# A change to a kernel

A Trainium2 kernel in raw Bass for eight cores. Each change is traced through the code before it is run; then its result is given, and at the end why.

## The inputs

From the reference program:

~~~python
kernel_name = 'mk_conv_preact_d4_conv_nhwc256_r4_4f69e1'
~~~

The reference program's inputs, by name, type and shape, before any split over the cores:

~~~text
x: float32 [2, 64, 64, 64]
L0_conv_kernel: float32 [3, 3, 2, 32, 64]
L0_conv_bias: float32 [64]
L1_conv_W: float32 [64, 64]
L2_conv_W: float32 [64, 64]
L3_conv_W_in: float32 [256, 64]
L3_conv_conv_w: float32 [128, 1, 4]
L3_conv_conv_b: float32 [128]
L3_conv_W_out: float32 [64, 128]
~~~

## The kernel

This version passes the check below. Parts that the changes do not touch are left out, as marked.

~~~python
from contextlib import ExitStack
import concourse.bass as bass
from concourse import mybir
F32 = mybir.dt.float32
F16 = mybir.dt.float16
U32 = mybir.dt.uint32
ALU = mybir.AluOpType
ACT = mybir.ActivationFunctionType
CORES = 8
B, IMG, C = 2, 64, 64
SHARES = CORES // B
T = IMG * IMG
HALVES = 2
HC = HALVES * C
HT = T // HALVES
HROWS = IMG // HALVES
QT = T // SHARES
SEAMS = SHARES
CTX = C // 2
LAYERS = 2
BANK = 512
CHUNKS = HT // BANK
TILES = T // 128
HTILES = HT // 128
DI = 128
TAPS = 4
GN_EPS = 1e-5
SIM_EPS = 1e-12
XN_SCALE = 256.0
P_SCALE = 2.0 ** 14
RELU_SCALE = P_SCALE ** 0.5 / XN_SCALE ** 2
T_SCALE = 16.0
EXPONENT = 0x7F800000
STEP_TILES = 4
GROUPS = T // BANK
PCOLS = STEP_TILES * BANK
COLUMNS = 2
QUAD = 32
QUADS = 128 // QUAD
LATER_GROUPS = {2: (6, 7, 4, 5), 4: (7, 6), 6: ()}
def blocks_in_order():
    order = []
    for g in range(0, GROUPS, COLUMNS):
        own = range(g, g + COLUMNS)
        inner = [(a, q) for a in own for q in own if q <= a]
        if g:
            inner.sort(key=lambda block: block[0] == block[1])
            order += inner + [(a, q) for a in LATER_GROUPS[g] for q in own]
        else:
            order += [(a, q) for q in own for a in range(q, CHUNKS)]
            order += [(a, q) for a in range(CHUNKS, GROUPS) for q in own]
    return order
BLOCKS = blocks_in_order()
STEPS = len(BLOCKS)
QUARTERED = [step for step, (a, g) in enumerate(BLOCKS) if a == g and COLUMNS <= g < GROUPS - COLUMNS]
TURNED = [step for step, (a, g) in enumerate(BLOCKS) if a != g or step in QUARTERED]
HALF_BANK = BANK // 2
HALF_TILES = STEP_TILES // 2
QUARTER = HALF_TILES * HALF_BANK
QUARTERED_COLS = PCOLS - QUARTER
AHEAD, MORE_AHEAD = 2, 3
TURN_LAG = 2
R_SLOTS, P_SLOTS, Q_SLOTS, TURN_SLOTS = 3, 4, 3, 4
PAIRS = (0, 2)
PARTIALS = [(0, a) for a in range(COLUMNS, GROUPS)] + [(2, 6), (2, 7), (4, 7)]
Y_BANKS = (4, 5, 4, 5, 6, 7, 4, 5)
Z_BANKS = (6, 7, 6, 7, 6, 7, 6, 7, 5)
def is_turned(step):
    return step in TURNED
def columns_of(step, tile):
    return HALF_BANK if step in QUARTERED and tile < HALF_TILES else BANK
def tiles_of(weights, step, e):
    if step not in QUARTERED:
        return weights[:, e * 2 * BANK:(e + 1) * 2 * BANK].rearrange("p (z c n) -> p z c n", z=HALF_TILES, c=2)
    if e == 0:
        return weights[:, 0:QUARTER].rearrange("p (z c n) -> p z c n", z=HALF_TILES, c=1)
    return weights[:, QUARTER:QUARTERED_COLS].rearrange("p (c z n) -> p z c n", z=HALF_TILES, c=2)
def made_cols(step):
    return slice(0, QUARTERED_COLS if step in QUARTERED else PCOLS)
def turned_before(step):
    return sum(k < step for k in TURNED)
def similar_until(step):
    return min(step + AHEAD + (step >= MORE_AHEAD), STEPS - 1) + 1
def squared_by_dve(step):
    return step == 0
def steps_done(kind, layer, step, others=False):
    return sum((kind(i) != others) * (layer + (i <= step)) for i in range(STEPS))
def partial_of(step):
    a, g = BLOCKS[step]
    first = g - g % COLUMNS
    return PARTIALS.index((first, a)) if (first, a) in PARTIALS else None
def sum_order():
    order = []
    for step in range(STEPS + TURN_LAG):
        if is_turned(step - TURN_LAG):
            a, g = BLOCKS[step - TURN_LAG]
            n = partial_of(step - TURN_LAG)
            order.append(("turned", step - TURN_LAG, ("y", a) if n is None else ("z", n)))
        if step < STEPS:
            order.append(("direct", step, ("y", BLOCKS[step][1])))
    return order
SUMS = sum_order()
FIRST_SUM = {to: (kind, step) for kind, step, to in reversed(SUMS)}
LAST_SUM = {to: (kind, step) for kind, step, to in SUMS}
EMPTIED = [[] for _ in range(STEPS)]
for kind, step, to in SUMS:
    if LAST_SUM[to] == (kind, step):
        EMPTIED[min(step + (TURN_LAG if kind == "turned" else 0) + 1, STEPS - 1)].append(to)
def group_of(to):
    return PARTIALS[to[1]][1] if to[0] == "z" else to[1]
LAST_TO = ("y", GROUPS - 1)
LAST_BANKS = (Y_BANKS[GROUPS - 1], PAIRS[0])
LAST_ADDED = {group_of(to): to for added in EMPTIED for to in added}
def bank_of(to):
    return (Z_BANKS if to[0] == "z" else Y_BANKS)[to[1]]
def bank_user_before(to):
    earlier = [other for other in FIRST_SUM if bank_of(other) == bank_of(to) and
               SUMS.index((*FIRST_SUM[other], other)) < SUMS.index((*FIRST_SUM[to], to))]
    return max(earlier, key=lambda other: SUMS.index((*FIRST_SUM[other], other)), default=None)
FIRST_KEYS = {a: step for step, (a, g) in reversed(list(enumerate(BLOCKS)))}
FIRST_QUERIES = {g: step for step, (a, g) in reversed(list(enumerate(BLOCKS)))}
NORMED = (3, 2, 0, 1)
VALUES_ORDER = (3, 2, 0, 1)
SQUARED_BY_ACT = (slice(0, BANK), slice(BANK, 2 * BANK), slice(2 * BANK, 2 * BANK + BANK // 2))
SQUARED_BY_DVE = (slice(3 * BANK, HT), slice(2 * BANK + BANK // 2, 3 * BANK))
LOW_AHEAD_OF_POOL = 2
SPREAD_BANKS = (4, 5)
VBATCH = 4
VALUE_BATCHES = HTILES // VBATCH
ROWS = BANK // IMG
LEAD = TAPS
STRIP_ROWS = HROWS + 2
TAP_ROWS = {0: 0, 2: CTX, 1: 2 * CTX}
CENTRE_ROW = 3 * CTX
NORM_PACK = 4
LAST_ROW = (HTILES // NORM_PACK - 1) * HALVES
CONST_WIDTHS = (128, HC, 128, LAST_ROW + 32, SEAMS)
START_WARM = 13
STRIPS_SHARED = 2
PLACED_WIDTHS = (3 * C, LAYERS * HC, 1)
WARM_PRODUCTS = ((0, 8), (10, 3), (6, 8), (10, 12))
OWN = 4
PIECE = QT // OWN
def half_of(h):
    return slice(h * C, (h + 1) * C)
def chunk(n):
    return slice(n * BANK, (n + 1) * BANK)
SHARED_COLS = [chunk(n) for n in range(CHUNKS - 1)] + [
    slice(HT - BANK, HT - BANK // 2), slice(HT - BANK // 2, HT)]
WITHIN_HALVES = (slice(0, BANK // 2), slice(BANK // 2, BANK))
SPARE_BANK = 5
def conv_bank(n, within):
    return SPARE_BANK if n == CHUNKS - 1 and within.start >= BANK // 2 else n
def own_piece(n):
    return slice(n * PIECE, (n + 1) * PIECE)
def strip_part(n):
    return 0 if n == 0 else n * ROWS + 2, (n + 1) * ROWS + 2
STRIP_INNER = slice(1, IMG - 1)
STRIP_EDGES = (
# ... lines 160 to 163 left out
class Chain:
    def __init__(self, eng, sem):
        self.eng, self.sem, self.n = eng, sem, 0
    def link(self, ins):
        self.n += 1
        ins.then_inc(self.sem, 1)
        self.eng.wait_ge(self.sem, self.n)
def build(nc, x, x_strips, constants, placed_weights, w_in, dw_w, dw_b, w_out, out):
    with ExitStack() as ctx:
        def sb(name, shape, dt=F32):
            return ctx.enter_context(nc.sbuf_tensor(name, shape, dt))
        def sem(name):
            return ctx.enter_context(nc.semaphore(name))
        X = sb("X", [HC, HT])
        Xn = sb("Xn", [HC, HT])
        Hn, Hsq = sb("Hn", [HC, HT]), sb("Hsq", [HC, HT])
        XS = sb("XS", [128, T], F16)
        XR = sb("XR", [128, T], F16)
        consts = sb("consts", [128, sum(CONST_WIDTHS)])
        starts = [sum(CONST_WIDTHS[:i]) for i in range(len(CONST_WIDTHS))]
        ident, quad_mean, strip_mean, tile_rows, mask = (
            consts[:, a:a + n] for a, n in zip(starts, CONST_WIDTHS))
        ones = sb("ones", [128, 128])
        placed = sb("placed", [128, sum(PLACED_WIDTHS)])
# ... lines 188 to 226 left out
        TW = sb("TW", [128, HALVES, HTILES, C])
        Rr = [sb(f"R{i}", [128, PCOLS])[:] for i in range(R_SLOTS)]
        Pp = [sb(f"P{i}", [128, PCOLS])[:] for i in range(P_SLOTS)]
        Pq = [sb(f"Pq{i}", [128, PCOLS])[:] for i in range(Q_SLOTS)]
        turned_P = sb("turned_P", [128, TURN_SLOTS, PCOLS])
        Pt = [turned_P[:, i, :] for i in range(TURN_SLOTS)]
        strips = turned_P[:].rearrange("p s n -> p (s n)")[:, 0:HALVES * STRIP_ROWS * IMG].rearrange(
            "p (h r w) -> p h r w", h=HALVES, w=IMG)
        strip = [strips[:, h] for h in range(HALVES)]
        seq = sb("seq", [2 * C, LEAD + QT])
        before = sb("before", [HC, TAPS - 1])
        Hs = sb("Hs", [2 * C, QT], F16)
        Su = [Xn[:, own_piece(n)] for n in range(OWN)]
        Sz = [Xn[:, own_piece(OWN + n)] for n in range(OWN)]
        Yg = [Hsq[:, own_piece(n)] for n in range(OWN)]
        PS = ctx.enter_context(nc.psum_tensor("PS", [128, 8, BANK], F32))
        def value_sums(v):
            return PS[:, v, :].rearrange("p (k h d) -> p h k d", h=HALVES, d=C)
        consts_loaded, placed_loaded, ssm_w_loaded = (
            sem(n) for n in ("consts_loaded", "placed_loaded", "ssm_w_loaded"))
        x_loaded = [sem(f"x_loaded{n}") for n in range(CHUNKS)]
        strip_loaded = [sem(f"strip_loaded{n}") for n in range(CHUNKS)]
        row_of_zeroed, rows_of_ready = sem("row_of_zeroed"), sem("rows_of_ready")
        ones_ready, eps_ready, seam_w_ready = sem("ones_ready"), sem("eps_ready"), sem("seam_w_ready")
        dve_step = sem("dve_step")
        wsq_ready, wnorm_ready, wstd_in, wstd_ready, wscaled_ready = (
            sem(n) for n in ("wsq_ready", "wnorm_ready", "wstd_in", "wstd_ready", "wscaled_ready"))
        wgate_ready, gate_lo_ready = sem("wgate_ready"), sem("gate_lo_ready")
        wtaps_ready, wtapsT_ready, w_last_ready = sem("wtaps_ready"), sem("wtapsT_ready"), sem("w_last_ready")
        stats_ready, gmean_ready, dev2_ready, gvar_ready, std_ready, norm_ready = (
            sem(n) for n in ("stats_ready", "gmean_ready", "dev2_ready", "gvar_ready", "std_ready", "norm_ready"))
        strip_dve_ready, strip_act_ready, conv_ready, x_updated = (
            sem(n) for n in ("strip_dve_ready", "strip_act_ready", "conv_ready", "x_updated"))
        h_ready, hsq_ready, hsq_dve_ready, n2_ready, n2max_ready, nrm_ready, inv_ready = (
            sem(n) for n in ("h_ready", "hsq_ready", "hsq_dve_ready", "n2_ready", "n2max_ready", "nrm_ready", "inv_ready"))
        bc_ready, xn_ready = sem("bc_ready"), sem("xn_ready")
        hi_ready = [sem(f"hi{h}_ready") for h in range(HALVES)]
        lo_ready = [sem(f"lo{h}_ready") for h in range(HALVES)]
        first_hi_crossed, first_lo_crossed = sem("first_hi_crossed"), sem("first_lo_crossed")
        keys_moved = [sem(f"keys{i}_moved") for i in range(CHUNKS)]
        queries_moved = [None] + [sem(f"queries{i}_moved") for i in range(1, GROUPS)]
        t_ready, tw_ready = sem("t_ready"), sem("tw_ready")
        s_ready, relu_done, sq_done, whole_ready, quads_turned, pv_done, turned_used, x_added, y_used, z_used = (
            sem(n) for n in ("s_ready", "relu_done", "sq_done", "whole_ready", "quads_turned", "pv_done", "turned_used",
                             "x_added", "y_used", "z_used"))
        last_half_summed = sem("last_half_summed")
        turned = [sem(f"turned{i}") for i in range(TURN_SLOTS)]
        def wait_squared(eng, layer, step):
            if squared_by_dve(step):
                eng.wait_ge(whole_ready, steps_done(squared_by_dve, layer, step))
            else:
                eng.wait_ge(sq_done, steps_done(squared_by_dve, layer, step, others=True))
        def nth_turned(layer, step):
            return layer * len(TURNED) + turned_before(step)
        def wait_turned(eng, n):
            eng.wait_ge(turned[n % TURN_SLOTS], 16 * QUADS * (n // TURN_SLOTS + 1))
        def wait_weights_used(eng, layer, step):
            if is_turned(step):
                eng.wait_ge(quads_turned, nth_turned(layer, step) + 1)
            eng.wait_ge(pv_done, layer * STEPS + step + 1)
        def wait_summed(eng, layer, to):
            kind, step = LAST_SUM[to]
            if kind == "turned":
                eng.wait_ge(turned_used, nth_turned(layer, step) + 1)
            else:
                eng.wait_ge(pv_done, layer * STEPS + step + 1)
        before_normed, before_ready, seq_first_ready, seq_second_ready, h_hi_ready, h_lo_ready = (
            sem(n) for n in ("before_normed", "before_ready", "seq_first_ready", "seq_second_ready", "h_hi_ready",
                             "h_lo_ready"))
        uz_ready, silu_done, gated_ready, o_ready, x_final, stored = (
            sem(n) for n in ("uz_ready", "silu_done", "gated_ready", "o_ready", "x_final", "stored"))
        block = ctx.enter_context(nc.Block())
        @block.sync
        def _(sp):
            for n in range(CHUNKS):
                sp.dma_start(X[:, chunk(n)], x[n]).then_inc(x_loaded[n], 16)
            sp.dma_start(consts[:], constants).then_inc(consts_loaded, 16)
            for n in range(CHUNKS):
                first, end = strip_part(n)
                sp.dma_start(strips[:, :, first:end, :], x_strips[:, :, first:end, :]).then_inc(strip_loaded[n], 16)
                if n == 0:
                    sp.dma_start(placed[:], placed_weights).then_inc(placed_loaded, 16)
            sp.dma_start(w_in_nat[:], w_in.rearrange("(s d) c -> d s c", s=2)).then_inc(ssm_w_loaded, 16)
            sp.dma_start(dw[:], dw_w.rearrange("d o k -> d (o k)")).then_inc(ssm_w_loaded, 16)
            sp.dma_start(dw_bias[:], dw_b.rearrange("(d o) -> d o", o=1)).then_inc(ssm_w_loaded, 16)
            sp.dma_start(w_out_nat[:], w_out).then_inc(ssm_w_loaded, 16)
            for layer in range(LAYERS):
                for i in range(1, CHUNKS):
                    own = chunk(i)
                    sp.wait_ge(lo_ready[0], layer * CHUNKS + i + 1)
                    sp.dma_start(XR[C:HC, own], XS[0:C, own]).then_inc(queries_moved[i], 16)
                    sp.dma_start(XR[0:C, own], XS[C:HC, own]).then_inc(queries_moved[i], 16)
                for i in range(CHUNKS):
                    cols = chunk(CHUNKS + i)
                    sp.wait_ge(hi_ready[1], layer * CHUNKS + i + 1)
                    sp.dma_start(XS[0:C, cols], XR[C:HC, cols]).then_inc(keys_moved[i], 16)
                    sp.wait_ge(lo_ready[1], layer * CHUNKS + i + 1)
                    sp.dma_start(XR[0:C, cols], XS[C:HC, cols]).then_inc(queries_moved[CHUNKS + i], 16)
                for step in TURNED:
                    n = nth_turned(layer, step)
                    slot = n % TURN_SLOTS
                    if n >= TURN_SLOTS:
                        sp.wait_ge(turned_used, n - TURN_SLOTS + 1)
                    sp.wait_ge(quads_turned, n + 1)
                    run = QUARTER // QUADS if step in QUARTERED else BANK
                    for q in range(QUADS):
                        sp.dma_start(Pt[slot][:, q * run:(q + 1) * run],
                                     Pq[n % Q_SLOTS][q * QUAD:(q + 1) * QUAD, 0:QUADS * run].rearrange(
                                         "r (b n) -> r b n", b=QUADS)).then_inc(turned[slot], 16)
            for n in range(OWN):
                sp.wait_ge(x_final, n + 1)
# ... lines 338 to 340 left out
        def _(pool):
# ... lines 342 to 344 left out
            for a in range(HTILES // NORM_PACK):
                view = row_of[:, a * NORM_PACK:(a + 1) * NORM_PACK, :].rearrange("r k (h c) -> r k h c", h=HALVES)
                nc.gpsimd.affine_select(out=view, in_=view, compare_op=ALU.not_equal, fill=1.0, base=-a * HALVES,
                                        pattern=[[-32, NORM_PACK], [-1, HALVES], [0, C]],
                                        channel_multiplier=1).then_inc(rows_of_ready, 1)
            pool.wait_ge(consts_loaded, 16)
            pool.wait_ge(placed_loaded, 16)
            for side, ky in enumerate((0, 2)):
                for k in range(SEAMS):
                    nc.gpsimd.tensor_tensor(conv_seam[:, side, k, :], conv_w[:, ky, :],
                                            mask[:, k:k + 1].to_broadcast([128, C]), ALU.mult).then_inc(seam_w_ready, 1)
            nc.gpsimd.tensor_tensor(w_sq[:], w_diag, w_diag, ALU.mult).then_inc(wsq_ready, 1)
            rows = half_of(1)
            for layer in range(LAYERS):
                pool.wait_ge(lo_ready[0], layer * CHUNKS + LOW_AHEAD_OF_POOL)
                for i in range(CHUNKS):
                    cols, at = chunk(i), chunk(CHUNKS + i)
                    pool.wait_ge(xn_ready, layer * CHUNKS + i + 1)
                    one = ones[rows, 0:1].to_broadcast([C, BANK])
                    nc.gpsimd.tensor_tensor(XR[rows, at], Xn[rows, cols], one, ALU.mult).then_inc(hi_ready[1], 1)
                    pool.wait_ge(hi_ready[1], layer * CHUNKS + i + 1)
                    nc.gpsimd.tensor_tensor(XS[rows, at], Xn[rows, cols], XR[rows, at], ALU.subtract).then_inc(
                        lo_ready[1], 1)
            other = half_of(1)
            pool.wait_ge(norm_ready, LAYERS + 2)
            nc.gpsimd.tensor_scalar(before[other, :], X[other, HT - (TAPS - 1):HT], gmean[other, 0:1], rstd[other, 0:1],
# ... lines 371 to 377 left out
        def _(act):
            def group_std(done):
                act.wait_ge(gmean_ready, done)
                nc.scalar.activation(dev2[:], PS[:, 6, 0:1], ACT.Square, bias=mv[:, 0:1], scale=-1.0).then_inc(dev2_ready, 1)
                act.wait_ge(gvar_ready, done)
                nc.scalar.activation(gstd[:], PS[:, 4, 0:1], ACT.Sqrt, bias=eps[:]).then_inc(std_ready, 1)
# ... lines 384 to 387 left out
            for n in range(CHUNKS):
                act.wait_ge(strip_loaded[n], 16)
                first, end = strip_part(n)
                for h in range(1 if n < STRIPS_SHARED else 0, HALVES):
                    part = strip[h][:, first:end, STRIP_INNER]
                    ins = nc.scalar.activation(part, part, ACT.Identity, bias=nshift[:], scale=rstd[:])
# ... lines 394 to 396 left out
            for layer in range(LAYERS):
                if layer == 1:
                    act.wait_ge(wtapsT_ready, 1)
                    nc.scalar.activation(w_taps[:].rearrange("p s d -> p (s d)"), PS[:, 3, 0:2 * DI], ACT.Copy)
                    nc.scalar.activation(gate_t[:], PS[0:C, 3, 2 * DI:3 * DI], ACT.Copy)
                    for half in (half_of(0), half_of(1)):
                        nc.scalar.activation(gate_hi[half, :], PS[0:C, 3, 2 * DI:3 * DI], ACT.Copy)
                    nc.scalar.activation(w_outT[:], PS[:, 3, 3 * DI:3 * DI + C], ACT.Copy).then_inc(w_last_ready, 1)
                group_std(layer + 2)
                act.wait_ge(norm_ready, layer + 2)
                for cols in SQUARED_BY_ACT:
                    nc.scalar.activation(Hsq[:, cols], X[:, cols], ACT.Square, bias=nshift[:],
                                         scale=rstd[:]).then_inc(hsq_ready, 1)
                for n, v in enumerate(VALUES_ORDER):
                    if n == 1:
                        act.wait_ge(n2max_ready, layer + 1)
                        nc.scalar.activation(nrm[:], n2[:], ACT.Sqrt).then_inc(nrm_ready, 1)
                    act.wait_ge(t_ready, layer * VALUE_BATCHES + n + 1)
                    nc.scalar.activation(TW[:, :, v * VBATCH:(v + 1) * VBATCH, :], value_sums(v), ACT.Copy).then_inc(
                        tw_ready, 1)
                def high_part(i):
                    act.wait_ge(xn_ready, layer * CHUNKS + i + 1)
                    cols = chunk(i)
                    nc.scalar.activation(XS[0:C, cols], Xn[0:C, cols], ACT.Copy).then_inc(hi_ready[0], 1)
                    if i == 0:
                        nc.scalar.activation(XR[C:HC, cols], Xn[0:C, cols], ACT.Copy).then_inc(first_hi_crossed, 1)
                def relu(step, parts=range(2)):
                    at = layer * STEPS + step
                    if at >= R_SLOTS:
                        wait_squared(act, *divmod(at - R_SLOTS, STEPS))
                    for e in parts:
                        bank = PAIRS[(at * 2 + e) % len(PAIRS)]
                        act.wait_ge(s_ready, at * 2 + e + 1)
                        cols = columns_of(step, e * HALF_TILES)
                        nc.scalar.activation(tiles_of(Rr[at % R_SLOTS], step, e),
                                             PS[:, bank:bank + 2, 0:cols].rearrange("p z (c n) -> p z c n", n=HALF_BANK),
                                             ACT.Relu, scale=RELU_SCALE).then_inc(relu_done, 1)
                def square(step):
                    at = layer * STEPS + step
                    act.wait_ge(relu_done, at * 2 + 2)
                    if at >= P_SLOTS:
                        wait_weights_used(act, *divmod(at - P_SLOTS, STEPS))
                    cols = made_cols(step)
                    nc.scalar.activation(Pp[at % P_SLOTS][:, cols], Rr[at % R_SLOTS][:, cols], ACT.Square).then_inc(sq_done, 1)
                for i in range(CHUNKS - 1):
                    high_part(i)
# ... lines 443 to 463 left out
        def _(dve):
# ... lines 465 to 486 left out
            def normalised(out_, in_, rows):
                return nc.vector.tensor_scalar(out_, in_, gmean[rows, 0:1], rstd[rows, 0:1], ALU.subtract, ALU.mult)
            def normalise_strips(n):
                dve.wait_ge(strip_loaded[n], 16)
                first, end = strip_part(n)
                if n < STRIPS_SHARED:
                    part = strip[0][:, first:end, STRIP_INNER]
                    normalised(part, part, slice(0, HC))
                for rows, edge in STRIP_EDGES:
                    part = strips[rows, :, first:end, edge]
                    ins = normalised(part, part, rows)
                ins.then_inc(strip_dve_ready, 1)
            def add_conv(n, cols):
                within = slice(cols.start - n * BANK, cols.stop - n * BANK)
                nc.vector.scalar_tensor_tensor(out=X[:, cols], in0=PS[:, conv_bank(n, within), within],
                                               scalar=conv_bias, in1=X[:, cols], op0=ALU.add,
                                               op1=ALU.add).then_inc(x_updated, 1)
            def scale_value_weights():
                flat = "p l n -> p (l n)"
                dve.wait_ge(wnorm_ready, 1)
                nc.vector.tensor_scalar(w_pow[:].rearrange(flat), PS[:, 4, 0:LAYERS * HC], 1e-30, None,
                                        ALU.max).then_inc(wstd_in, 1)
                dve.wait_ge(wstd_ready, 1)
                bits = w_pow[:].rearrange(flat).bitcast(U32)
                link(nc.vector.tensor_scalar(bits, bits, EXPONENT, None, ALU.bitwise_and))
                mirrored = w_sq[:].rearrange(flat).bitcast(U32)
                link(nc.vector.tensor_scalar(mirrored, bits, EXPONENT, None, ALU.bitwise_xor))
                nc.vector.scalar_tensor_tensor(out=w_scaled[:], in0=w_diag, scalar=T_SCALE / 2, in1=w_sq[:],
                                               op0=ALU.mult, op1=ALU.mult).then_inc(wscaled_ready, 1)
            def output_scales():
                dve.wait_ge(wscaled_ready, 1)
                for l in range(LAYERS):
                    ins = nc.vector.scalar_tensor_tensor(out=w_sq[:, l, :], in0=w_pow[:, l, :],
                                                         scalar=1.0 / (T_SCALE * P_SCALE), in1=ident,
                                                         op0=ALU.mult, op1=ALU.mult)
                link(ins)
                link(nc.vector.tensor_reduce(out=y_unscale[:], in_=w_sq[:], axis=mybir.AxisListType.X, op=ALU.add))
# ... lines 524 to 540 left out
            def split_gate():
                dve.wait_ge(w_last_ready, 1)
                for half in (half_of(0), half_of(1)):
                    nc.vector.tensor_tensor(gate_lo[half, :], gate_t[:], gate_hi[0:C, :], ALU.subtract).then_inc(
                        gate_lo_ready, 1)
            group_norm(1, mean_column=1, entries=CHUNKS)
# ... lines 547 to 559 left out
            for layer in range(LAYERS):
# ... lines 561 to 578 left out
                def unit_vectors(i):
                    dve.wait_ge(bc_ready, layer * CHUNKS + i + 1)
                    cols = chunk(i)
                    nc.vector.tensor_tensor(Xn[:, cols], PS[:, SPREAD_BANKS[i % 2], :], Hn[:, cols], ALU.mult).then_inc(
                        xn_ready, 1)
                def low_part(i):
                    rows, cols = half_of(0), chunk(i)
                    dve.wait_ge(hi_ready[0], layer * CHUNKS + i + 1)
                    nc.vector.tensor_tensor(XS[C:HC, cols], Xn[rows, cols], XS[rows, cols], ALU.subtract).then_inc(
                        lo_ready[0], 1)
                    if i == 0:
                        dve.wait_ge(lo_ready[0], layer * CHUNKS + 1)
                        nc.vector.tensor_copy(XR[rows, cols], XS[C:HC, cols]).then_inc(first_lo_crossed, 1)
# ... lines 592 to 597 left out
                def turn_quads(step):
                    at, n = layer * STEPS + step, nth_turned(layer, step)
                    wait_squared(dve, layer, step)
                    if n >= Q_SLOTS:
                        wait_turned(dve, n - Q_SLOTS)
                    tiles, first = (HALF_TILES, QUARTER) if step in QUARTERED else (STEP_TILES, 0)
                    squares = tiles * tiles * 128
                    nc.vector.transpose(
                        Pq[n % Q_SLOTS][:, 0:squares].rearrange("p (b j k r) -> p k j b r", b=QUADS, j=tiles, k=tiles),
                        Pp[at % P_SLOTS][:, first:first + squares].rearrange("p (k j r b) -> p k j b r", k=tiles, j=tiles,
                                                                             b=QUADS)
                    ).then_inc(quads_turned, 1)
                def whole_square(step):
                    at = layer * STEPS + step
                    dve.wait_ge(relu_done, at * 2 + 2)
                    if at >= P_SLOTS:
                        wait_weights_used(dve, *divmod(at - P_SLOTS, STEPS))
                    cols = made_cols(step)
                    relu = Rr[at % R_SLOTS][:, cols]
                    nc.vector.tensor_tensor(Pp[at % P_SLOTS][:, cols], relu, relu, ALU.mult).then_inc(whole_ready, 1)
                def add_to_image(group, bank, freed, part, within=slice(0, BANK)):
                    nonlocal added
                    first = group % CHUNKS * BANK
# ... lines 621 to 630 left out
                def add_sums(group):
                    wait_summed(dve, layer, ("y", group))
                    for part in range(2):
                        add_to_image(group, Y_BANKS[group], y_used, part)
                def add_partial(n):
                    wait_summed(dve, layer, ("z", n))
                    for part in range(2):
                        add_to_image(PARTIALS[n][1], Z_BANKS[n], z_used, part)
                def statistics(n):
                    return nc.vector.bn_stats(bn[:, n, :], X[:, SHARED_COLS[n]])
                def add_last_halves():
                    for n, within in enumerate(WITHIN_HALVES):
                        if n == 0:
                            dve.wait_ge(last_half_summed, layer + 1)
                        else:
                            dve.wait_ge(turned_used, (layer + 1) * len(TURNED))
                        for part in range(2):
                            add_to_image(GROUPS - 1, LAST_BANKS[n], y_used if n else None, part, within)
                        dve.wait_ge(x_added, added)
                        ins = statistics(CHUNKS - 1 + n)
                    return ins
# ... lines 652 to 688 left out
            def into_image(n):
                dve.wait_ge(o_ready, n + 1)
                nc.vector.tensor_tensor(X[own, own_piece(n)], PS[0:C, 4 + n, 0:PIECE], X[own, own_piece(n)],
                                        ALU.add).then_inc(x_final, 1)
# ... lines 693 to 700 left out
        def _(pe):
            mm = nc.tensor.matmul
            def keep_warm(products):
                for _ in range(products):
                    mm(PS[:, 7, 0:128], ones[:], ones[:], start=True, stop=True)
            def group_means(done, means=quad_mean):
                keep_warm(WARM_PRODUCTS[done - 1][0])
                pe.wait_ge(stats_ready, done)
                ins = mm(PS[:, 6, 0:1], quad_mean, mv[:, 0:1], start=True, stop=True)
                if means is not quad_mean:
                    ins = mm(PS[:, 6, 1:2], means, mv[:, 0:1], start=True, stop=True)
                ins.then_inc(gmean_ready, 1)
                mm(PS[:, 4, 0:1], means, mv[:, 1:2], start=True, stop=False)
                pe.wait_ge(dev2_ready, done)
                mm(PS[:, 4, 0:1], means, dev2[:], start=False, stop=True).then_inc(gvar_ready, 1)
                keep_warm(WARM_PRODUCTS[done - 1][1])
            pe.wait_ge(ones_ready, 1)
# ... lines 718 to 721 left out
            for n in range(CHUNKS):
# ... lines 723 to 728 left out
                def operand(h, ky, cols):
                    first = n * ROWS + ky + cols.start // IMG
                    return strip[h][:, first:first + (cols.stop - cols.start) // IMG, :].rearrange("p r w -> p (r w)")
                def taps(h, ky, cols, weights, start=False, stop=False):
                    return mm(PS[half_of(h), conv_bank(n, cols), cols], weights, operand(h, ky, cols), start=start, stop=stop)
                for cols in [slice(0, BANK)] if n < CHUNKS - 1 else WITHIN_HALVES:
# ... lines 735 to 740 left out
                    if touched.start < touched.stop:
                        pe.wait_ge(seam_w_ready, 2 * SEAMS)
                        for h in range(HALVES):
                            seam = (h * CHUNKS + n + 1) // 2 % SEAMS
                            taps(h, seam_ky, touched, conv_seam[:, 0 if seam_above else 1, seam, :])
                    for h in range(HALVES):
                        ins = taps(h, full_ky, cols, conv_w[:, full_ky, :], stop=True)
                    ins.then_inc(conv_ready, 1)
                if n == 0:
                    pe.wait_ge(wsq_ready, 1)
                    mm(PS[:, 4, 0:LAYERS * HC], ones[:], w_sq[:].rearrange("p l n -> p (l n)"), start=True,
                       stop=True).then_inc(wnorm_ready, 1)
            def transpose_last_weights():
                pe.wait_ge(wtaps_ready, 1)
                for s in range(2):
                    nc.tensor.transpose(PS[:, 3, s * DI:(s + 1) * DI],
                                        w_taps_nat[:, 2 * s:2 * s + 2, :].rearrange("d t c -> d (t c)"), ident)
                pe.wait_ge(wgate_ready, 1)
                nc.tensor.transpose(PS[0:C, 3, 2 * DI:3 * DI], gate_nat[:], ident)
                nc.tensor.transpose(PS[:, 3, 3 * DI:3 * DI + C], w_out_nat[:], ident[0:C, 0:C]).then_inc(
                    wtapsT_ready, 1)
            for layer in range(LAYERS):
# ... lines 763 to 765 left out
                def values(v):
                    for i in range(VBATCH):
                        k = v * VBATCH + i
                        ins = mm(PS[:, v, i * HC:(i + 1) * HC],
                                 Hn[:, k * 128:(k + 1) * 128], w_scaled[:, layer, :], start=True, stop=True)
                    ins.then_inc(t_ready, 1)
                def spread(i):
                    if i >= 2:
                        pe.wait_ge(xn_ready, layer * CHUNKS + i - 1)
                    for k in range(STEP_TILES):
                        ins = mm(PS[:, SPREAD_BANKS[i % 2], k * 128:(k + 1) * 128], row_of[:, i * STEP_TILES + k, :], inv[:],
                                 start=True, stop=True)
                    ins.then_inc(bc_ready, 1)
                if layer == 0:
# ... lines 780 to 782 left out
                def wait_normed(v):
                    pe.wait_ge(h_ready, layer * len(NORMED) + NORMED.index(v) + 1)
                def squared_norms(cols, start=False, stop=False):
                    for k in range(cols.start // 128, cols.stop // 128):
                        at = LAST_ROW - k // NORM_PACK * HALVES
                        rows = slice(k % NORM_PACK * 32, (k % NORM_PACK + 1) * 32)
                        ins = mm(PS[rows, 7, 0:128], tile_rows[:, at:at + 32], Hsq[:, k * 128:(k + 1) * 128],
                                 start=start, stop=stop)
                    return ins
# ... lines 792 to 801 left out
                pe.wait_ge(hsq_ready, (layer + 1) * len(SQUARED_BY_ACT))
                squared_norms(SQUARED_BY_ACT[2], stop=True)
                pe.wait_ge(hsq_dve_ready, (layer + 1) * len(SQUARED_BY_DVE))
                squared_norms(SQUARED_BY_DVE[1], stop=True).then_inc(n2_ready, 1)
                for v in other_values:
                    wait_normed(v)
# ... lines 808 to 811 left out
                def similarities(step):
                    a, g = BLOCKS[step]
                    at = layer * STEPS + step
                    if step == FIRST_KEYS[a]:
                        half, i = divmod(a, CHUNKS)
                        pe.wait_ge(lo_ready[half], layer * CHUNKS + i + 1)
                        if half == 1:
                            pe.wait_ge(keys_moved[i], (layer + 1) * 16)
                    if step == FIRST_QUERIES[g]:
                        if g == 0:
                            pe.wait_ge(first_hi_crossed, layer + 1)
                            pe.wait_ge(first_lo_crossed, layer + 1)
                        else:
                            pe.wait_ge(queries_moved[g], (layer + 1) * (32 if g < CHUNKS else 16))
                    for jj in range(STEP_TILES):
                        pair = at * 2 + jj // 2
                        bank = PAIRS[pair % len(PAIRS)] + jj % 2
                        if jj % 2 == 0 and step * 2 + jj // 2 >= len(PAIRS):
                            pe.wait_ge(relu_done, pair - len(PAIRS) + 1)
                        if step == 0 and jj == 0:
                            pe.wait_ge(tw_ready, (layer + 1) * VALUE_BATCHES)
                        j = a * STEP_TILES + jj
                        keys, cols = XS[:, j * 128:(j + 1) * 128], columns_of(step, jj)
                        queries = slice(g * BANK, g * BANK + cols)
                        mm(PS[:, bank, 0:cols], keys, XS[:, queries], start=True, stop=False)
                        ins = mm(PS[:, bank, 0:cols], keys, XR[:, queries], start=False, stop=True)
                        if jj % 2 == 1:
                            ins.then_inc(s_ready, 1)
                def values_of(group, tile):
                    return divmod(group * STEP_TILES + tile, HTILES)
                def wait_bank(kind, step, to):
                    if FIRST_SUM[to] != (kind, step):
                        return
                    earlier = bank_user_before(to)
                    if earlier is not None:
                        kind, n = earlier
                        pe.wait_ge(*((z_used, layer * len(PARTIALS) + n + 1) if kind == "z" else
                                     (y_used, layer * GROUPS + n + 1)))
                    elif layer:
                        pe.wait_ge(y_used, layer * GROUPS)
                def weighted_sums(step):
                    a, g = BLOCKS[step]
                    at, to = layer * STEPS + step, ("y", g)
                    wait_squared(pe, layer, step)
                    if step == 0:
                        pe.wait_ge(xn_ready, (layer + 1) * CHUNKS)
                    wait_bank("direct", step, to)
                    first, last = FIRST_SUM[to] == ("direct", step), LAST_SUM[to] == ("direct", step)
                    for nth, jj in enumerate([2, 3, 0, 1] if step in QUARTERED else range(STEP_TILES)):
                        half, tile = values_of(a, jj)
                        sums = PS[half_of(jj % 2), Y_BANKS[g], 0:columns_of(step, jj)]
                        ins = mm(sums.rearrange("p (c n) -> p c n", n=HALF_BANK), TW[:, half, tile, :],
                                 tiles_of(Pp[at % P_SLOTS], step, jj // HALF_TILES)[:, jj % HALF_TILES], start=(first and nth < 2),
                                 stop=(last and nth >= STEP_TILES - 2))
                    ins.then_inc(pv_done, 1)
                def turned_sums(step):
                    a, g = BLOCKS[step]
                    n, partial = nth_turned(layer, step), partial_of(step)
                    to = ("y", a) if partial is None else ("z", partial)
                    bank = bank_of(to)
                    wait_turned(pe, n)
                    wait_bank("turned", step, to)
                    first, last = FIRST_SUM[to] == ("turned", step), LAST_SUM[to] == ("turned", step)
                    tiles = HALF_TILES if step in QUARTERED else STEP_TILES
                    cols = slice(BANK - tiles * 128, BANK)
                    for jj in range(tiles):
                        half, tile = values_of(g, jj)
                        keys = Pt[n % TURN_SLOTS][:, 0:tiles * tiles * 128].rearrange(
                            "p (q j k r) -> p j k q r", q=QUADS, j=tiles, r=QUAD)[:, jj]
                        ins = mm(PS[half_of(jj % 2), bank, cols].rearrange("p (k q r) -> p k q r", q=QUADS, r=QUAD),
                                 TW[:, half, tile, :], keys, start=(first and jj < 2), stop=(last and jj >= tiles - 2))
                    ins.then_inc(turned_used, 1)
                def last_sums():
                    turned_step, step = STEPS - 1 - TURN_LAG, STEPS - 1
                    n, at = nth_turned(layer, turned_step), layer * STEPS + step
                    wait_bank("turned", turned_step, LAST_TO)
                    wait_squared(pe, layer, step)
                    pe.wait_ge(relu_done, (layer + 1) * STEPS * 2)
                    for bank, cols in zip(LAST_BANKS, WITHIN_HALVES):
                        for jj in range(STEP_TILES):
                            half, tile = values_of(BLOCKS[step][0], jj)
                            ins = mm(PS[half_of(jj % 2), bank, cols], TW[:, half, tile, :],
                                     Pp[at % P_SLOTS][:, jj * BANK + cols.start:jj * BANK + cols.stop], start=(jj < 2),
                                     stop=False)
                    ins.then_inc(pv_done, 1)
                    wait_turned(pe, n)
                    tiles = BANK // HALVES // 128
                    for half_bank, (bank, cols) in enumerate(zip(LAST_BANKS, WITHIN_HALVES)):
                        for jj in range(STEP_TILES):
                            half, tile = values_of(BLOCKS[turned_step][1], jj)
                            keys = Pt[n % TURN_SLOTS].rearrange(
                                "p (q j k r) -> p j k q r", q=QUADS, j=STEP_TILES, r=QUAD)[:, jj]
                            ins = mm(PS[half_of(jj % 2), bank, cols].rearrange("p (k q r) -> p k q r", q=QUADS, r=QUAD),
                                     TW[:, half, tile, :], keys[:, half_bank * tiles:(half_bank + 1) * tiles],
                                     start=False, stop=(jj >= STEP_TILES - 2))
                        ins.then_inc(turned_used if half_bank else last_half_summed, 1)
                for step in range(STEPS - 1):
                    for similar in range(similar_until(step - 1) if step else 0, similar_until(step)):
                        similarities(similar)
                    if is_turned(step - TURN_LAG):
                        turned_sums(step - TURN_LAG)
                    weighted_sums(step)
                last_sums()
                pe.wait_ge(y_used, layer * GROUPS + Y_BANKS.index(7) + 1)
            group_means(LAYERS + 2)
            pe.wait_ge(w_last_ready, 1)
            pe.wait_ge(gate_lo_ready, 2)
            pe.wait_ge(before_ready, 2)
            def out_product(n):
                pe.wait_ge(gated_ready, n + 1)
                mm(PS[0:C, 4 + n, 0:PIECE], w_outT[:], Yg[n], start=True, stop=True).then_inc(o_ready, 1)
            for n in range(OWN):
                pe.wait_ge(seq_first_ready, n + 1)
                pe.wait_ge(seq_second_ready, n + 1)
                at = LEAD - 1 + n * PIECE
                for s in range(2):
                    mm(PS[:, n, 0:PIECE], w_taps[:, s, :], seq[:, at - 2 * s:at - 2 * s + PIECE], start=(s == 0),
                       stop=(s == 1))
                pe.wait_ge(h_lo_ready, n + 1)
                mm(PS[:, n, PIECE:2 * PIECE], gate_hi[:], Hs[:, own_piece(n)], start=True, stop=False)
                mm(PS[:, n, PIECE:2 * PIECE], gate_lo[:], Hs[:, own_piece(n)], start=False, stop=True).then_inc(uz_ready, 1)
                if n >= 2:
                    out_product(n - 2)
            for n in range(OWN - 2, OWN):
                out_product(n)
_WEIGHTS = ['L3_conv_W_in', 'L3_conv_conv_w', 'L3_conv_conv_b', 'L3_conv_W_out']
def kernel(**inputs):
    import numpy as _np
    import concourse.bacc as _bacc
    from concourse import mybir as _mybir
    from concourse.bass_utils import run_bass_kernel_spmd as _run
    x = _np.asarray(inputs["x"])
    turn = IMG // SHARES
    weights = {f"in_{name}_dram": _np.ascontiguousarray(inputs[name]) for name in _WEIGHTS}
    group_of = _np.arange(HC) % C // 2
    strip_group = _np.concatenate([_np.arange(CTX)] * 3 + [_np.arange(CTX, C)]) // 2
# ... lines 948 to 958 left out
    diagonal = _np.zeros((HC, LAYERS, HC), dtype=x.dtype)
    for l, w in enumerate(sim_w):
        for h in range(HALVES):
            diagonal[half_of(h), l, half_of(h)] = w
    bias = _np.concatenate([conv_b] * HALVES)[:, None]
    placed = _np.concatenate([taps.reshape(128, -1), diagonal.reshape(HC, -1), bias], axis=1).astype(x.dtype)
    cores = []
    for core in range(CORES):
        b, q = divmod(core, SHARES)
        turned = _np.roll(x[b], -q * turn, axis=0)
        rows = turned.reshape(HALVES, HT, C).transpose(0, 2, 1).reshape(HC, HT)
        strips = _np.zeros((128, HALVES, STRIP_ROWS, IMG), dtype=x.dtype)
        for h in range(HALVES):
            near = _np.take(turned, range(h * HROWS - 1, (h + 1) * HROWS + 1), axis=0, mode="wrap").transpose(2, 0, 1)
            strips[TAP_ROWS[0]:TAP_ROWS[0] + CTX, h, :, 1:] = near[:CTX, :, :-1]
            strips[TAP_ROWS[1]:TAP_ROWS[1] + CTX, h] = near[:CTX]
# ... lines 975 to 977 left out
        seams[:, (SHARES - q) % SHARES] = 0.0
        by_chunks = rows.reshape(HC, CHUNKS, BANK).transpose(1, 0, 2)
        cores.append({"in_x_dram": _np.ascontiguousarray(by_chunks), "in_strips_dram": strips,
                      "in_constants_dram": _np.concatenate(fixed + [seams], axis=1),
                      "in_placed_dram": placed, **weights})
    nc = _bacc.Bacc("TRN2", target_bir_lowering=False, num_devices=CORES)
    args = [nc.dram_tensor(name, a.shape, _mybir.dt.from_np(a.dtype), kind="ExternalInput").ap()
            for name, a in cores[0].items()]
    args.append(nc.dram_tensor("out_0_dram", (C, QT), _mybir.dt.float32, kind="ExternalOutput").ap())
# ... lines 987 to 991 left out
~~~

## The check

Each version is built for the chip and then run in the instruction-level simulator with its race detector on. The run must end, and the outputs must be finite and agree with the reference within bounds. A version can fail by a data race, a semaphore race, a deadlock, NaN or inf, wrong values, a read of memory that it has not written, or a refusal by the build. The simulator fills memory that was never written with NaN and refuses most reads of bytes that still belong to an earlier tile.

## Change 1, to the kernel above

~~~diff
--- before.py
+++ after.py
@@ -52,7 +52,7 @@
     return order
 BLOCKS = blocks_in_order()
 STEPS = len(BLOCKS)
-QUARTERED = [step for step, (a, g) in enumerate(BLOCKS) if a == g and COLUMNS <= g < GROUPS - COLUMNS]
+QUARTERED = [step for step, (a, g) in enumerate(BLOCKS) if a == g]
 TURNED = [step for step, (a, g) in enumerate(BLOCKS) if a != g or step in QUARTERED]
 HALF_BANK = BANK // 2
 HALF_TILES = STEP_TILES // 2
@@ -105,7 +105,8 @@
 EMPTIED = [[] for _ in range(STEPS)]
 for kind, step, to in SUMS:
     if LAST_SUM[to] == (kind, step):
-        EMPTIED[min(step + (TURN_LAG if kind == "turned" else 0) + 1, STEPS - 1)].append(to)
+        emptied_at = step + (TURN_LAG if kind == "turned" else 0) + 1
+        EMPTIED[emptied_at if emptied_at < STEPS - 3 else STEPS - 1].append(to)
 def group_of(to):
     return PARTIALS[to[1]][1] if to[0] == "z" else to[1]
 LAST_TO = ("y", GROUPS - 1)
@@ -269,7 +270,7 @@
         s_ready, relu_done, sq_done, whole_ready, quads_turned, pv_done, turned_used, x_added, y_used, z_used = (
             sem(n) for n in ("s_ready", "relu_done", "sq_done", "whole_ready", "quads_turned", "pv_done", "turned_used",
                              "x_added", "y_used", "z_used"))
-        last_half_summed = sem("last_half_summed")
+        last_half_summed, last_but_one_summed = sem("last_half_summed"), sem("last_but_one_summed")
         turned = [sem(f"turned{i}") for i in range(TURN_SLOTS)]
         def wait_squared(eng, layer, step):
             if squared_by_dve(step):
@@ -286,7 +287,9 @@
             eng.wait_ge(pv_done, layer * STEPS + step + 1)
         def wait_summed(eng, layer, to):
             kind, step = LAST_SUM[to]
-            if kind == "turned":
+            if to == ("y", GROUPS - COLUMNS):
+                eng.wait_ge(last_but_one_summed, layer + 1)
+            elif kind == "turned":
                 eng.wait_ge(turned_used, nth_turned(layer, step) + 1)
             else:
                 eng.wait_ge(pv_done, layer * STEPS + step + 1)
@@ -880,31 +883,46 @@
                             "p (q j k r) -> p j k q r", q=QUADS, j=tiles, r=QUAD)[:, jj]
                         ins = mm(PS[half_of(jj % 2), bank, cols].rearrange("p (k q r) -> p k q r", q=QUADS, r=QUAD),
                                  TW[:, half, tile, :], keys, start=(first and jj < 2), stop=(last and jj >= tiles - 2))
-                    ins.then_inc(turned_used, 1)
+                    if step == STEPS - 2:
+                        ins.then_inc(last_but_one_summed, 1)
+                    else:
+                        ins.then_inc(turned_used, 1)
                 def last_sums():
                     turned_step, step = STEPS - 1 - TURN_LAG, STEPS - 1
                     n, at = nth_turned(layer, turned_step), layer * STEPS + step
-                    wait_bank("turned", turned_step, LAST_TO)
+                    turned_sums(STEPS - 2)
+                    wait_bank("direct", step, LAST_TO)
                     wait_squared(pe, layer, step)
                     pe.wait_ge(relu_done, (layer + 1) * STEPS * 2)
-                    for bank, cols in zip(LAST_BANKS, WITHIN_HALVES):
-                        for jj in range(STEP_TILES):
+                    for c, bank in enumerate(LAST_BANKS):
+                        for jj in range(c * HALF_TILES, STEP_TILES):
                             half, tile = values_of(BLOCKS[step][0], jj)
-                            ins = mm(PS[half_of(jj % 2), bank, cols], TW[:, half, tile, :],
-                                     Pp[at % P_SLOTS][:, jj * BANK + cols.start:jj * BANK + cols.stop], start=(jj < 2),
-                                     stop=False)
+                            weights = tiles_of(Pp[at % P_SLOTS], step, jj // HALF_TILES)[:, jj % HALF_TILES]
+                            ins = mm(PS[half_of(jj % 2), bank, WITHIN_HALVES[c]], TW[:, half, tile, :], weights[:, c],
+                                     start=(jj - c * HALF_TILES < 2), stop=False)
                     ins.then_inc(pv_done, 1)
                     wait_turned(pe, n)
-                    tiles = BANK // HALVES // 128
-                    for half_bank, (bank, cols) in enumerate(zip(LAST_BANKS, WITHIN_HALVES)):
+                    for c, bank in enumerate(LAST_BANKS):
                         for jj in range(STEP_TILES):
                             half, tile = values_of(BLOCKS[turned_step][1], jj)
                             keys = Pt[n % TURN_SLOTS].rearrange(
                                 "p (q j k r) -> p j k q r", q=QUADS, j=STEP_TILES, r=QUAD)[:, jj]
-                            ins = mm(PS[half_of(jj % 2), bank, cols].rearrange("p (k q r) -> p k q r", q=QUADS, r=QUAD),
-                                     TW[:, half, tile, :], keys[:, half_bank * tiles:(half_bank + 1) * tiles],
-                                     start=False, stop=(jj >= STEP_TILES - 2))
-                        ins.then_inc(turned_used if half_bank else last_half_summed, 1)
+                            sums = PS[half_of(jj % 2), bank, WITHIN_HALVES[c]]
+                            ins = mm(sums.rearrange("p (k q r) -> p k q r", q=QUADS, r=QUAD), TW[:, half, tile, :],
+                                     keys[:, c * HALF_TILES:(c + 1) * HALF_TILES], start=False,
+                                     stop=(c == 0 and jj >= STEP_TILES - 2))
+                        if c == 0:
+                            ins.then_inc(last_half_summed, 1)
+                    n = nth_turned(layer, step)
+                    wait_turned(pe, n)
+                    for jj in range(HALF_TILES):
+                        half, tile = values_of(BLOCKS[step][1], jj)
+                        keys = Pt[n % TURN_SLOTS][:, 0:QUARTER].rearrange(
+                            "p (q j k r) -> p j k q r", q=QUADS, j=HALF_TILES, r=QUAD)[:, jj]
+                        sums = PS[half_of(jj % 2), LAST_BANKS[1], WITHIN_HALVES[1]]
+                        ins = mm(sums.rearrange("p (k q r) -> p k q r", q=QUADS, r=QUAD), TW[:, half, tile, :], keys,
+                                 start=False, stop=True)
+                    ins.then_inc(turned_used, 3)
                 for step in range(STEPS - 1):
                     for similar in range(similar_until(step - 1) if step else 0, similar_until(step)):
                         similarities(similar)
~~~

### Trace

1. The hunks, in order.
 - `QUARTERED` now holds every block with a == g, so `TURNED` grows with it.
 - `EMPTIED`: anything due at STEPS-3 or later moves to STEPS-1.
 - New semaphore `last_but_one_summed`.
 - `wait_summed` uses it for ("y", 6).
 - `turned_sums` increments it instead of `turned_used` for step STEPS-2.
 - `last_sums`: calls `turned_sums(STEPS - 2)`, changes the `wait_bank` arguments, writes the two banks of `LAST_BANKS` with quartered weights, adds a turned part for the last step, and increments `turned_used` by 3.

2. Numbers. GROUPS = 8, CHUNKS = 4. The g=0 pass gives steps 0-14, with (0,0) at 0 and (1,1) at 4. The g=2 pass gives 15-25. The g=4 pass is (5,4),(4,4),(5,5),(7,4),(7,5),(6,4),(6,5), steps 26-32. The g=6 pass is (7,6),(6,6),(7,7), steps 33-35. STEPS = 36. `QUARTERED` was 16,17,27,28 and now adds 0,4,34,35. `TURNED` goes from 32 entries to all 36, so `nth_turned` is layer*36 + step.

3. Does `turned_used` still count correctly? The main loop runs steps 0..34 and calls `turned_sums` for 0..32, which is 33 increments. Step 34 increments only `last_but_one_summed`. The end adds 3, giving 36 per layer. DVE's `dve.wait_ge(turned_used, (layer + 1) * len(TURNED))` asks for 36. SP for n=35 asks for 35-4+1 = 32, for n=36 asks for 33, and for n=39 asks for 36. All are reachable, and TensorE matmuls complete in program order, so one increment of 3 on the last covers the three sums.

4. Is the last block's shape right? For step 35, `tiles_of(..., 0)` has c=1 and is indexed only by c=0 with jj 0,1. For c=1 the loop is `range(HALF_TILES, STEP_TILES)`, jj 2,3, where `tiles_of(..., 1)` has c=2. The columns 256:512 lack direct tiles 0,1, and those come from the new turned part: values jj 0,1 and `Pt[...][:, 0:QUARTER]`, with QUARTER = 512. SP fills run*QUADS = 128*4 = 512 columns for a quartered step. The missing quarter is supplied once.

5. Start flags: bank c=0 starts on jj 0 and 1 (PSUM halves 0 and 1). Bank c=1 starts on jj 2 and 3, since `jj - c * HALF_TILES < 2`. Each partition half gets one start before its other sums, and later products use start=False. The quadrants differ between halves, so neither start clears the other.

6. Steps 0 and 4: `whole_square(0)` uses `made_cols`, 1536 columns; `turn_quads(0)` reads 512:1024 of P, inside those. ("y",0) starts with direct 0 and gets turned 0 at step 2. ("y",1) starts with turned 1 at step 3, and turned 4 follows at step 6. No read passes the written columns.

7. Banks at the end. `Y_BANKS[7]` is 5 and `PAIRS[0]` is 0, so `LAST_BANKS` = (5, 0). Bank 0 is guarded by `pe.wait_ge(relu_done, (layer + 1) * STEPS * 2)`, which covers ACT's last read. Who used bank 5 before? `Z_BANKS[8]` is 5, and partial 8 is (4,7). Blocks (7,4) and (7,5), steps 29 and 30, sum into ("z",8) at steps 31 and 32. `bank_user_before(("y",7))` therefore names ("z",8), and the needed wait is `z_used >= layer*9 + 9`.

8. Is that wait still made? The new line is `wait_bank("direct", step, LAST_TO)`, with step 35. `wait_bank` begins `if FIRST_SUM[to] != (kind, step): return`. In `sum_order`, iteration 35 appends ("turned", 33, ("y",7)) first, because (7,6) has no partial (first = 6, and (6,7) is not in `PARTIALS`), then ("direct", 35, ("y",7)). `FIRST_SUM`, built over the reversed list, keeps the earliest: ("turned", 33). That differs from ("direct", 35), so the call returns without a wait. The removed call `wait_bank("turned", turned_step, LAST_TO)` matched it and did wait.

9. Does another wait cover the read of bank 5? `LAST_SUM[("z",8)]` is ("turned", 30), so `emptied_at` = 30+2+1 = 33. With `emptied_at < STEPS - 3`, that is 33 < 33, false, so ("z",8) moves to `EMPTIED[35]`; it was at 33. DVE's `add_partial(8)` reads bank 5 in its last step's work.
 - `turned_sums(34)` calls `wait_turned(pe, 34)`, which needs DVE's `turn_quads(34)` and the DMAs. Its `wait_bank` returns, since ("y",6) starts with turned 31.
 - `wait_squared(35)` needs ACT's square. That needs `relu_done` and the weights of step 31 used; neither waits on `z_used`.
 - `relu_done` at 72 per layer is ACT's own work after PE's similarities.
 - The wait on `turned` for step 35 comes after the bank 5 writes.
 None reaches the DVE read of ("z",8). The DVE loop that walks `EMPTIED` is left out, as is part of `add_to_image`. The printed table puts this read among step 35's additions, with ("y",6), whose wait itself needs `turn_quads(34)` already done.

10. Effect: PE issues `start=True` products into bank 5, columns 0:256, while DVE may still be adding ("z",8) out of bank 5. The Trainium skill's PSUM page says that TensorE writing while VectorE reads one bank and quadrant is a collision, and that engines must be guarded by bank. Overwriting the partial would also spoil the sum, but the unordered accesses come first.

11. Remaining: can the delayed additions deadlock? ("y",5) is in bank 7 and no later sum of the layer waits on it. The layer's closing `y_used` wait comes after all PE work. `last_but_one_summed` is incremented before PE waits on the turned copy of step 35, so DVE's wait for ("y",6) is served. No cycle appears in the printed lines.

12. Weighing: counts, shapes and start flags agree. The one fault is the no-op bank wait in `last_sums`, made more exposed by moving ("z",8) to step 35. It applies in both layers, on any schedule, as a missing order between PE's write and DVE's read of PSUM bank 5. The forecast is that the race detector reports it first.

Verdict before the run: it fails with a data race (chance of passing: 7 in 100).

### Result

The version failed with a data race.

~~~text
PsumBankConflict: PSUM bank conflict (core 0): PE WRITE(PS) and the earlier DVE READ(PS) both use PSUM bank 5, partitions 0-31, and nothing orders them: the earlier instruction is DVE instruction #150 and engine PE is only synchronized with DVE instructions through #148.
Prior Instruction I-1704 : DVE TensorScalarPtr wait:S[x_added]>=26 out=[dt.float32@X_set+132608:[[2048, 64], [1, 512]]] in=[dt.float32@PS_set+2560:[[4096, 64], [1, 512]], dt.float32@y_unscale_set+128:[[2, 64], [1, 1]], dt.float32@X_set+132608:[[2048, 64], [1, 512]]] op0=AluOpType.mult reverse0=False op1=AluOpType.add reverse1=False apply_transpose=False is_tensor_scalar_addr=False is_scalar_tensor_tensor=True is_tensor_tensor_scan=False negate_second_output=False  update:S[x_added]++1
Current Instruction I-2984 :  PE Matmult wait:S[relu_done]>=72 out=[dt.float32@PS_set+2560:[[4096, 64], [1, 256]]] in=[dt.float32@P3_set:[[2048, 128], [1, 256]], dt.float32@TW_set+1792:[[2048, 128], [1, 64]]] start_tensor_calc=True stop_tensor_calc=False tile_size=(128, 64) tile_position=(0, 0) 
~~~

## Trying a fix

Step 8 found it. The full-width DVE read at PS_set+2560 (bank 5) is likely partial ("z", 8), waiting for x_added 26; PE's 256-column write there has only relu_done 72. The call must name FIRST_SUM's key, ("turned", 33), to wait on z_used 9.

~~~diff
--- before.py
+++ after.py
@@ -892,5 +892,5 @@
                     n, at = nth_turned(layer, turned_step), layer * STEPS + step
                     turned_sums(STEPS - 2)
-                    wait_bank("direct", step, LAST_TO)
+                    wait_bank("turned", turned_step, LAST_TO)
                     wait_squared(pe, layer, step)
                     pe.wait_ge(relu_done, (layer + 1) * STEPS * 2)
~~~

The key now matches, so PE waits for z_used 9 in layer 0 and 18 in layer 1 before bank 5 is written. The risk is a deadlock, since ("z", 8) is added with step 35. It precedes ("y", 6) there, and turned_sums(34) comes before the new wait, so no cycle appears. The left-out DVE loop and a hidden second fault are the remaining doubt. Chance of passing: 88 in 100.

The patched version passed the check.

The run confirms that the restored wait orders PE behind the reader of bank 5, in the simulator; the patched version was not run on a chip. It cures the fault and keeps every other changed line. A direct wait for `z_used` at `(layer + 1) * len(PARTIALS)` before those products would state the same order (not run). The message bears out "likely": `X_set+132608` is partition 64, column 1536, the columns of group 7, and the read is 512 columns wide, while the additions of ("y", 7) are in halves; that leaves ("z", 8). That DVE makes step 35's additions in the order of the `EMPTIED` list rests on left-out lines.

## Why change 1 failed

The rule comes from the code: `wait_bank` acts only when its kind and step equal `FIRST_SUM[to]`, and otherwise emits nothing. Before the change, the call with `"turned", turned_step` matched and protected the bank. A chip is at risk too (not run): the Trainium skill's PSUM page gives a collision error for a TensorE write beside a VectorE read of one bank and quadrant, and an early overwrite would lose the partial sum.

The trace in hindsight. The forecast was right, by the real cause. Step 8 decided it; steps 7 and 9 supplied the earlier user of the bank and showed that no other wait covers it. Step 9 placed the DVE read through `EMPTIED`, with the loop that walks it and part of `add_to_image` left out; the message confirms a read of that bank, though not its exact place in the queue. The patched version keeps every other changed line, so its run settles the doubts in steps 3 and 11 for the simulator: the increment of 3, the delayed additions and the new semaphore neither deadlock nor spoil values there.

To carry over. When a rewrite changes the arguments of a wait helper that is keyed on a recorded first use, or changes that record, evaluate the helper's condition with the new values: a mismatch emits no wait at all. The record need not name the first write in the code: in both versions `last_sums` issues the direct products of step 35 first, while `FIRST_SUM` names ("turned", 33). Check this especially where the same change delays the reader that empties the bank.
